# Inverted-bottleneck convolution block and quantised feed-forward block over 32 images

A Trainium2 kernel in raw Bass, and a series of changes to it. Each change is traced through the code, then its result is given.

The kernel processes 32 images as a software pipeline: in iteration `i`, image `a` goes through the expand, depthwise, gating and projection stages, image `b = i - 1` through the feed-forward and shift stages, and image `n = i + 1` through its first normalisation. `schedule` builds one list of steps per iteration, and each of the five engines walks that list and emits only its own part of each step. The tensor engine fills three ring banks of PSUM that `with_ring` deals out, the scalar and vector engines evacuate them into buffers such as `Hm`, `ACC4` and `X`, Pool runs Newton steps for reciprocal square roots, and sync issues the DMAs. Nothing is ordered implicitly between engines: every hand-over in the steps is a semaphore whose wait value, that of `constants_ready` apart, is computed from the image index and a count per image. `at` clamps a negative wait value to zero in the iterations whose index is a Python integer.

## The inputs

The reference program's inputs, by name, type and shape:

~~~text
x: float32 [32, 96, 56, 56]
L0_conv_w_exp: float32 [576, 96]
L0_conv_g1: float32 [576]
L0_conv_b1: float32 [576]
L0_conv_m1: float32 [576]
L0_conv_v1: float32 [576]
L0_conv_w_dw: float32 [576, 1, 3, 3]
L0_conv_g2: float32 [576]
L0_conv_b2: float32 [576]
L0_conv_m2: float32 [576]
L0_conv_v2: float32 [576]
L0_conv_w_se1: float32 [24, 576]
L0_conv_b_se1: float32 [24]
L0_conv_w_se2: float32 [576, 24]
L0_conv_b_se2: float32 [576]
L0_conv_w_proj: float32 [96, 576]
L0_conv_g3: float32 [96]
L0_conv_b3: float32 [96]
L0_conv_m3: float32 [96]
L0_conv_v3: float32 [96]
L0_ffn_W1: float32 [384, 96]
L0_ffn_b1: float32 [384]
L0_ffn_W2: float32 [96, 384]
L0_ffn_b2: float32 [96]
L1_conv_w1: float32 [96, 96]
L1_conv_b1: float32 [96]
L1_conv_w21: float32 [96, 96]
L1_conv_b21: float32 [96]
L1_conv_w22: float32 [96, 96]
L1_conv_b22: float32 [96]
L1_conv_w3: float32 [96, 96]
L1_conv_b3: float32 [96]
L1_conv_gn1_w: float32 [96]
L1_conv_gn1_b: float32 [96]
L1_conv_gn2_w: float32 [96]
L1_conv_gn2_b: float32 [96]
L1_ffn_W1: float32 [384, 96]
L1_ffn_b1: float32 [384]
L1_ffn_W2: float32 [96, 384]
L1_ffn_b2: float32 [96]
~~~

## The kernel

This version passes the check below. Parts that the changes do not touch are left out, as marked.

~~~python
import concourse.bass as bass
from concourse import mybir
fp32, fp16, fp8, i32 = mybir.dt.float32, mybir.dt.float16, mybir.dt.float8e5, mybir.dt.int32
ALU = mybir.AluOpType
ACT = mybir.ActivationFunctionType
NIMG, C, HH, WW = 32, 96, 56, 56
NPOS = HH * WW
ROWS = 7
NT = HH // ROWS
TW = ROWS * WW
MID, SEH = 576, 24
NCH = MID // 128
CW = MID - NCH * 128
NCK = NCH + 1
PW = WW + 2
TAPS = 9
HALF = HH // 2
NT4 = HALF // ROWS
HID, NHC = 4 * C, 4 * C // 128
GP = WW + 1
GLEN = (HH + 2) * GP + 2
SW = ROWS * GP
VR, VW = 32, NPOS // 32
VT = VR // NT
NEWT = 12
RSQRT_SEED = float(0x5F3759DF)
EPS_BN, EPS_LNC, EPS_LNT, EPS_GN = 1e-3, 1e-6, 1e-5, 1e-5
EPS_B = (EPS_LNT, EPS_LNC, EPS_LNT)
RING = 3
def weave(*lists):
    at = [((n + 0.5) / len(x), j, s) for j, x in enumerate(lists) for n, s in enumerate(x)]
    return [s for _, _, s in sorted(at, key=lambda a: a[:2])]
def lagged(first, second, lag):
    out = []
    for t in range(NT + lag):
        if t < NT:
            out += first(t)
        if t >= lag:
            out += second(t - lag)
    return out
def schedule(do_a, do_b, do_next):
    def halves(k):
        return [("dw", k, h, j) for h in range(2) for j in range(TAPS)] if do_a else []
    dw0, dw1, dw2, dw3 = (halves(k) for k in range(NCH))
    dw0 = dw0[TAPS:]
    next_dw = [("dw", 0, 0, j) for j in range(TAPS)] if do_next else []
    silu2 = [[("silu2", k, h) for h in range(2)] if do_a else [] for k in range(NCH)]
    expand = [[("expand", k, t) for t in range(NT)] if do_a else [] for k in range(NCH)]
    expand4 = [("pad4",)] + [("expand4", t) for t in range(NT4)] + [("halo4",)] if do_a else []
    dw4 = [s for t in range(NT4) for s in (("dw4", t), ("dw4_more", t, 3), ("dw4_more", t, 6))] if do_a else []
    se = [("se1",), ("se2",), ("se3",)] if do_a else []
    def ffn(f):
        n = 2 * f
        lags = 3 if f else 5
        return [[("norm", n, t), ("up", f, t)] * (t < NT) + [("quant", f, t - 1)] * (1 <= t <= NT)
                + [("down", f, t - 2)] * (2 <= t <= NT + 1) + [("add", f, t - 3)] * (3 <= t <= NT + 2)
                + ([("center", 1, t - 4)] * (4 <= t <= NT + 3) + [("var", 1, t - 5)] * (t >= 5)) * (f == 0)
                for t in range(NT + lags)]
    b = do_b
    next_ln = lagged(lambda t: [("center_a", t)], lambda t: [("var_a", t)], 1) if do_next else []
    next_expand = lagged(lambda t: [("norm_a", t)], lambda t: [("expand", 0, t)], 1) if do_next else []
    f0 = ffn(0) if b else [[]] * (NT + 5)
    f1 = ffn(1) if b else [[]] * (NT + 3)
    conv1 = lagged(lambda t: [("norm", 1, t)], lambda t: [("conv1", t)], 1)
    combos = [("gelu1", 0)] + [s for t in range(NT) for s in
                               ([("gelu1", t // 2 + 1)] if t % 2 == 0 and t // 2 + 1 < NT // 2 else [])
                               + [("shift", t)] + ([("combo", t - 1)] if t else [])
                               + ([("sum", t - 3)] if t > 2 else [])] \
        + [("combo", NT - 1), ("sum", NT - 3), ("sum", NT - 2), ("sum", NT - 1)]
    ln2 = []
    for t in range(NT + 2):
        ln2 += [("conv3", t)] * (t < NT) + [("center", 2, t - 1)] * (1 <= t <= NT) + [("var", 2, t - 2)] * (t > 1)
    def if_b(*x):
        return list(x) if b else []
    def flat(groups):
        return sum(groups, [])
    out = if_b(("rstd", 0))
    out += weave(expand[1], dw0[:6]) + silu2[0][:1]
    out += weave(flat(f0[:2]), dw0[6:])
    out += silu2[0][1:] + ([("load_x",)] if do_next else [])
    out += weave(flat(f0[2:6]), expand4, dw1[:5])
    out += weave(flat(f0[6:]), dw1[5:12], dw4[:7])
    out += if_b(("rstd", 1))
    out += weave(dw1[12:16], dw4[7:])
    out += weave(conv1 if b else [], dw1[16:], expand[2])
    out += if_b(("gn", 0))
    out += weave(expand[3], dw2[:4])
    out += weave(combos if b else [], dw2[4:17], next_ln)
    out += if_b(("gn", 1))
    out += [("rstd_a",)] if do_next else []
    out += silu2[1] + dw2[17:] + silu2[2][:1] + dw3[:2]
    out += if_b(("gn_weights",))
    out += weave(ln2 if b else [], dw3[2:8])
    out += if_b(("rstd", 2))
    out += silu2[2][1:] + weave(dw3[8:], next_expand)
    out += silu2[3] + f1[0] + se[:1] + f1[1] + se[1:]
    tail = []
    for t in range(NT + 2):
        tail += [("proj", t)] * (t < NT) + [("center", 0, t - 1)] * (1 <= t <= NT) + [("var", 0, t - 2)] * (t > 1)
    tail = weave(tail if do_a else [], flat(f1[2:]))
    return out + tail[:-12] + weave(tail[-12:], next_dw)
USES_RING = ("center_a", "center", "expand", "expand4", "halo4", "dw4", "proj")
def with_ring(steps, before):
    users = list(before)
    out = []
    for s in steps:
        if s[0] in USES_RING:
            prev = users[-RING][:2] if len(users) >= RING else None
            bank = (users[-1][2] + 1) % RING if users else 0
            out.append((s, bank, prev))
            users.append((s, 0, bank))
        elif s[0] == "dw4_more":
            held = [u for u in users[-RING:] if u[0] == ("dw4", s[1])]
            out.append((s, held[0][2], None))
        else:
            out.append((s, None, None))
    return out, [(s, 1, bank) for s, _, bank in users[-RING:]]
def program(nc, x, w, out, s_dram, var_dram_a, var_dram_b):
    sb = nc.alloc_sbuf_tensor
    X = [sb(f"x{n}", [C, NPOS], fp32) for n in range(2)]
    XCA = sb("xc_a", [C, NPOS], fp32)
    Hm = [sb(f"mid{n}", [128, PW * PW], fp32) for n in range(2)]
    ACC = [sb(f"conv{k}", [128, NPOS], fp32) for k in range(NCH)]
    ACC4 = sb("conv4", [128, HALF * WW], fp32)
    SQA = [sb(f"sq_a{n}", [C, TW], fp32) for n in range(2)]
    RA = [sb(f"r_a{n}", [C, TW], fp32) for n in range(2)]
    XCB = sb("xc_b", [C, NPOS], fp32)
    XN8 = sb("xn8", [C, NPOS], fp8)
    G = sb("g", [C, GLEN], fp32)
    SH = [sb(f"shifted{n}", [C, 4, SW], fp32) for n in range(2)]
    n16, n8 = NHC * TW, NHC * TW // 2
    HB = sb("hidden", [128, n16 + n8], fp32)
# ... lines 133 to 137 left out
    T = [buf[0:C, 0:4 * TW].rearrange("p (k v n) -> p k v n", k=2, v=2) for buf in (T0, HB)]
    Y2 = [sb(f"ffn_out{n}", [C, TW], fp16) for n in range(2)]
    SQB = [sb(f"sq_b{n}", [C, TW], fp32) for n in range(2)]
    RB = [sb(f"r_b{n}", [C, TW], fp32) for n in range(2)]
    WEXP = sb("w_exp", [C, MID], fp32)
    BN = sb("bn", [128, 8, NCK], fp32)
    SCB = sb("bn_affine", [128, 4, NCK], fp32)
    WDW = sb("w_dw", [128, NCK, TAPS], fp32)
    BSE2 = sb("b_se2", [128, NCK], fp32)
    WP = sb("w_proj", [128, NCK, C], fp32)
    WPS = sb("w_proj_gated", [128, NCK, C], fp32)
# ... lines 149 to 153 left out
    DG = sb("w_dw_diag", [128, TAPS, 128], fp32)
    CEN = sb("centering", [C, C], fp32)
    MEAN = sb("mean_w", [C, C], fp32)
    ROW = sb("row_select", [C, VR - 1 + C], fp32)
# ... lines 158 to 164 left out
    SUMS = sb("pool_sums", [128, 2 * NCH + NT4], fp32)
    S1 = sb("se_hidden", [SEH, 1], fp32)
    GATE = sb("gate", [128, 3, NCK], fp32)
    V = {th: sb(f"var_{th}", [VR, VW], fp32) for th in "ab"}
    Y = {th: sb(f"rstd_{th}", [VR, VW], fp32) for th in "ab"}
    TMP = {th: sb(f"newton_{th}", [VR, VW], fp32) for th in "ab"}
    ST = sb("bn_stats", [C, NT, 6], fp32)
    GN = sb("gn_small", [C, 12], fp32)
    AG_M, AG_V, MU, DV, EV, GV, GY, GT, GA, GC, GM, B3C = range(12)
    banks = [nc.alloc_psum_tensor(f"bank{n}", [128, 512], fp32) for n in range(4)]
    ring, small = banks[:RING], banks[3]
    PB = nc.alloc_psum_tensor("b_banks", [128, 4, 512], fp32)
    VPS = {"a": small[0:C, 0:VW], "b": small[0:C, 128:128 + VW]}
    SEP1, SEP2 = small[0:SEH, 256:257], small[:, 260:260 + NCK]
    GNP = PB[0:C, 3, 400:404]
    names = """weights_loaded late_loaded constants_ready setup_dve setup_pool
        settled x_loaded centered_a squared_a varsummed_a seed_a rstd_a rstd_stored_a normed_a xplus_a s_stored
        expanded activated1 pads_cleared convolved activated2 convolved4 activated2_4
        se_matmul se_scalar se_vector projected layer0_done
        centered_b squared_b varsummed_b seed_b rstd_b rstd_stored_b normed_b
        up_done up_evacuated biased quantised down_done down_evacuated down_biased ffn_added
        conv1_done conv1_evacuated stats_done gn_vector gn_matmul gn_pool gelu1_done
        combos_done gelus_done pair_added gelus_added w3_scaled conv3_done conv3_added""".split()
    sem = {n: nc.alloc_semaphore(n) for n in names}
    rstd_loaded = {th: [nc.alloc_semaphore(f"rstd_loaded_{th}{n}") for n in range(2)] for th in "ab"}
    s_loaded = [nc.alloc_semaphore(f"s_loaded{n}") for n in range(2)]
    shifted = [nc.alloc_semaphore(f"shifted{n}") for n in range(2)]
    stored = [nc.alloc_semaphore(f"stored{t}") for t in range(NT)]
    N_EXP = NCH * NT + NT4 + 1
    N_ACT1 = NCH * NT + NT4 + 2
    MM0 = (0, NT, 2 * NT + NT4 + 1, 3 * NT + NT4 + 1, 2 * NT)
    ACT0 = (0, NT, 2 * NT + NT4 + 2, 3 * NT + NT4 + 2, 2 * NT)
    N_DW = NCH * 2 * TAPS
    N_SHIFT = 9
    GN_V, GN_P = 7, NEWT + 3
    def at(count):
        return max(count, 0) if isinstance(count, int) else count
    def settle(eng, i):
        if not isinstance(i, int):
            eng.sem_inc(sem["settled"], 1)
    def tile(buf, t, p=C):
        return buf[0:p, t * TW:(t + 1) * TW]
    def mid_rows(n, r, rows, lo=0, hi=128, c=1):
        return Hm[n][lo:hi, :].rearrange("p (h w) -> p h w", w=PW)[:, r:r + rows, c:c + WW]
    def g_rows(r, rows):
        a = (r + 1) * GP + 1
        return G[:, a:a + rows * GP].rearrange("p (h w) -> p h w", w=GP)[:, :, 0:WW]
    def rows(ap):
        return ap.rearrange("p (h w) -> p h w", w=WW)
    def wait_bank(pe, prev, m):
# ... lines 215 to 223 left out
        elif name == "expand":
            k, t = a
            pe.wait_ge(sem["activated1"], at(N_ACT1 * (i + (k == 0)) + ACT0[k] + t + 1))
        elif name == "expand4":
            pe.wait_ge(sem["activated1"], at(N_ACT1 * i + ACT0[NCH] + a[0] + 1))
        elif name == "halo4":
            pe.wait_ge(sem["activated1"], at(N_ACT1 * i + ACT0[NCH] + NT4 + 2))
        elif name == "dw4":
            pe.wait_ge(sem["activated2_4"], at(NT4 * i + a[0] + 1))
        elif name == "proj":
            pe.wait_ge(sem["layer0_done"], at(NT * i + a[0] + 1))
    def gpsimd_newton(y, v, tmp, s, base):
        n = 0
        for _ in range(3):
            for op in range(4):
                if n:
                    nc.gpsimd.wait_ge(sem[s], at(base + n))
                    settle(nc.gpsimd, base)
                if op == 0:
                    ins = nc.gpsimd.tensor_tensor(tmp, y, y, ALU.mult)
                elif op == 1:
                    ins = nc.gpsimd.tensor_tensor(tmp, tmp, v, ALU.mult)
                elif op == 2:
                    ins = nc.gpsimd.tensor_scalar(tmp, tmp, -0.5, 1.5, ALU.mult, ALU.add)
                else:
                    ins = nc.gpsimd.tensor_tensor(y, y, tmp, ALU.mult)
                ins.then_inc(sem[s], 1)
                n += 1
    def vector_seed(y, v, s, base):
        nc.vector.wait_ge(sem[s], at(base + 1))
        nc.vector.tensor_scalar(y.bitcast(i32), v.bitcast(i32), 1, None, ALU.logical_shift_right)\
            .then_inc(sem[s], 1)
        nc.vector.wait_ge(sem[s], at(base + 2))
        nc.vector.tensor_scalar(y.bitcast(i32), y.bitcast(i32), -1.0, RSQRT_SEED, ALU.mult, ALU.add)\
            .then_inc(sem[s], 1)
    def sync_steps(sp, steps, i, parity):
        a, b, n = i, i - 1, i + 1
        XA, XB = X[parity], X[1 - parity]
        has_next = any(s[0][0] == "norm_a" for s in steps)
        def rstd_out(th, base_newton, count, m_norm):
            sp.wait_ge(sem[f"rstd_{th}"], at(base_newton))
            dram = var_dram_a if th == "a" else var_dram_b
            sp.dma_start(dram.rearrange("(r c) -> r c", c=VW), Y[th][:, :])\
                .then_inc(sem[f"rstd_stored_{th}"], 16)
            sp.wait_ge(sem[f"rstd_stored_{th}"], at(16 * count))
            settle(sp, i)
        def rstd_in(th, t, q, norm_before):
            buf = (RA if th == "a" else RB)[t % 2]
            sp.wait_ge(sem[f"normed_{th}"], at(norm_before))
            dram = var_dram_a if th == "a" else var_dram_b
            sp.dma_start(buf[:, :], dram[t * TW:(t + 1) * TW].partition_broadcast(C))\
                .then_inc(rstd_loaded[th][t % 2], 16)
        for (name, *arg), _, _ in steps:
            if name == "load_x":
# ... lines 278 to 289 left out
                t = arg[0]
                rstd_in("a", t, None, NT * n + t - 1 if t >= 2 else 0)
                if t >= 2:
                    store_s(sp, n, t - 2, XA)
                if t == NT - 1:
                    store_s(sp, n, t - 1, XA)
                    store_s(sp, n, t, XA)
            elif name == "rstd":
                L = arg[0]
                q = 3 * b + L
                sp.wait_ge(sem["normed_b"], at(NT * q))
                rstd_out("b", NEWT * (q + 1), q + 1, None)
            elif name == "norm":
                L, t = arg
                rstd_in("b", t, None, NT * (3 * b + L) + t - 1)
            elif name == "shift":
                t = arg[0]
                sp.wait_ge(sem["gelu1_done"], at(NT // 2 * b + min((ROWS * t + ROWS) // (2 * ROWS) + 1, NT // 2)))
                settle(sp, i)
                sp.wait_ge(sem["combos_done"], at(2 * (NT * b + t - 1)))
                a0 = (ROWS * t + 1) * GP + 1
                for g in range(3):
                    d = g - 1
                    for kind, off in enumerate((-d, -d * GP - d, -d * GP, -d * GP + d)):
                        if d == 0:
                            if kind == 0:
                                sp.dma_start(SH[t % 2][32:64, :, :],
                                             G[32:64, a0:a0 + SW].unsqueeze(1).to_broadcast([32, 4, SW]))\
                                    .then_inc(shifted[t % 2], 16)
                            continue
                        sp.dma_start(SH[t % 2][32 * g:32 * g + 32, kind, :],
                                     G[32 * g:32 * g + 32, a0 + off:a0 + off + SW])\
                            .then_inc(shifted[t % 2], 16)
            elif name == "proj":
                t = arg[0]
                if t == 0:
                    sp.wait_ge(sem["s_stored"], at(16 * NT * (a + 1)))
                    settle(sp, i)
                    if has_next:
                        sp.wait_ge(sem["normed_a"], at(NT * (n + 1)))
                    for u in range(2):
                        load_s(sp, a, u)
                elif t + 1 < NT:
                    load_s(sp, a, t + 1)
            elif name == "add" and arg[0] == 1:
                t = arg[1]
                sp.wait_ge(sem["ffn_added"], at(2 * NT * b + NT + t + 1))
                settle(sp, i)
                sp.dma_start(out[b, :, t * TW:(t + 1) * TW], tile(XB, t)).then_inc(stored[t], 16)
    def store_s(sp, n, t, XA):
        sp.wait_ge(sem["xplus_a"], at(NT * n + t + 1))
        settle(sp, n)
        sp.dma_start(s_dram[n, :, t * TW:(t + 1) * TW], tile(XA, t)).then_inc(sem["s_stored"], 16)
    def load_s(sp, a, t):
        sp.wait_ge(sem["layer0_done"], at(NT * a + t - 1 if t >= 2 else 0))
        settle(sp, a)
        sp.dma_start(RA[t % 2][:, :], s_dram[a, :, t * TW:(t + 1) * TW]).then_inc(s_loaded[t % 2], 16)
    def tensor_steps(pe, steps, i, parity):
        a, b, n = i, i - 1, i + 1
        XA, XB = X[parity], X[1 - parity]
        has_next = any(s[0][0] == "norm_a" for s in steps)
        mm = nc.tensor.matmul
        def var_rows(th, t, sq):
            for j in range(VT):
                r = VT * t + j
                last = mm(VPS[th], ROW[:, VR - 1 - r:VR - 1 - r + C], sq[:, j * VW:(j + 1) * VW],
                          start=(r == 0), stop=(r == VR - 1))
            last.then_inc(sem[f"varsummed_{th}"], 1)
        def taps4(bank, t, first):
            for j in range(first, first + 3):
                dy, dx = divmod(j, 3)
                last = mm(ring[bank][:, 0:TW], DG[:, j, :], mid_rows(0, 1 + ROWS * t + dy, ROWS, c=dx),
                          start=(j == 0), stop=(j == TAPS - 1))
            return last
        for (name, *arg), bank, prev in steps:
            if name == "center_a":
                t = arg[0]
                if t == 0:
                    pe.wait_ge(sem["x_loaded"], at(16 * (n + 1)))
                wait_bank(pe, prev, i)
                mm(ring[bank][0:C, 0:TW], CEN[:, :], tile(XA, t), start=True, stop=True)\
                    .then_inc(sem["centered_a"], 1)
            elif name == "var_a":
# ... lines 373 to 386 left out
            elif name == "expand4":
                t = arg[0]
                wait_bank(pe, prev, i)
                for h in range(2):
                    last = mm(ring[bank][CW * h:CW * h + CW, 0:TW], WEXP[:, 128 * NCH:MID],
                              tile(XCA, NT4 * h + t), start=True, stop=True)
                last.then_inc(sem["expanded"], 1)
            elif name == "halo4":
                wait_bank(pe, prev, i)
                for h, r in enumerate((HALF, HALF - 1)):
                    last = mm(ring[bank][CW * h:CW * h + CW, 0:WW], WEXP[:, 128 * NCH:MID],
                              XCA[:, r * WW:(r + 1) * WW], start=True, stop=True)
                last.then_inc(sem["expanded"], 1)
            elif name == "dw4":
                t = arg[0]
                pe.wait_ge(sem["activated1"], at(N_ACT1 * a + ACT0[NCH] + NT4 + 2))
                pe.wait_ge(sem["pads_cleared"], at(2 * (a + 1)))
                wait_bank(pe, prev, i)
                taps4(bank, t, 0)
            elif name == "dw4_more":
                t, j = arg
                last = taps4(bank, t, j)
                if j + 3 == TAPS:
                    last.then_inc(sem["convolved4"], 1)
            elif name == "se1":
                pe.wait_ge(sem["activated2"], at(2 * NCH * (a + 1)))
                pe.wait_ge(sem["activated2_4"], at(NT4 * (a + 1)))
                pe.wait_ge(sem["seed_b"], at(9 * b + 7))
                if has_next:
                    pe.wait_ge(sem["seed_a"], at(3 * n + 1))
                for j in range(2 * NCH + NT4):
                    last = mm(SEP1, SE1[:, min(j // 2, NCH), :], SUMS[:, j:j + 1], start=(j == 0),
                              stop=(j == 2 * NCH + NT4 - 1))
                last.then_inc(sem["se_matmul"], 1)
            elif name == "se2":
                pe.wait_ge(sem["se_scalar"], at(2 * a + 1))
                for k in range(NCK):
                    last = mm(SEP2[:, k:k + 1], SE2[:, 128 * k:128 * k + 128], S1[:, :], start=True, stop=True)
                last.then_inc(sem["se_matmul"], 1)
            elif name == "proj":
                t = arg[0]
# ... lines 428 to 457 left out
            elif name == "up":
# ... lines 459 to 462 left out
                for c in range(NHC):
                    last = mm(PB[:, c, 0:TW], W1Q[:, f, 128 * c:128 * c + 128], tile(XN8, t),
                              start=True, stop=True)
                last.then_inc(sem["up_done"], 1)
            elif name == "down":
                f, t = arg
# ... lines 469 to 471 left out
                for c in range(NHC):
                    last = mm(PB[0:C, 3, 0:TW], W2Q[:, f, c, :], Q8[t % 2][:, c, :],
                              start=(c == 0), stop=(c == NHC - 1))
                last.then_inc(sem["down_done"], 1)
            elif name == "conv1":
                t = arg[0]
# ... lines 478 to 495 left out
            elif name == "combo":
                t = arg[0]
                pe.wait_ge(shifted[t % 2], at(16 * N_SHIFT * (NT // 2 * b + t // 2 + 1)))
                for p in range(2):
                    if t:
# ... lines 501 to 503 left out
                    for v in range(2):
                        last = mm(rows(PB[0:C, 2 * p + v, 0:TW]), WL1[:, 1 + p, :],
                                  SH[t % 2][:, 2 * p + v, :].rearrange("p (h w) -> p h w", w=GP)[:, :, 0:WW],
                                  start=True, stop=True)
                    last.then_inc(sem["combos_done"], 1)
            elif name == "conv3":
                t = arg[0]
# ... lines 511 to 517 left out
    def scalar_steps(act, steps, i, parity):
        a, b, n = i, i - 1, i + 1
        f = nc.scalar.activation
        def center_out(src, xc, sq, s):
            f(xc, src, ACT.Copy)
            f(sq, src, ACT.Square).then_inc(sem[s], 1)
        for (name, *arg), bank, _ in steps:
            if name == "center_a":
                t = arg[0]
                if t == 0:
                    act.wait_ge(sem["expanded"], at(N_EXP * n))
                    act.wait_ge(sem["xplus_a"], at(NT * n))
                act.wait_ge(sem["varsummed_a"], at(NT * n + t - 1))
                act.wait_ge(sem["centered_a"], at(NT * n + t + 1))
                center_out(ring[bank][0:C, 0:TW], tile(XCA, t), SQA[t % 2][:, :], "squared_a")
            elif name == "expand":
                k, t = arg
                m = n if k == 0 else a
                if k == 2:
                    act.wait_ge(sem["convolved4"], at(NT4 * (m + 1)))
                elif t in (0, NT4 - 1):
                    before = N_DW * m + TAPS * 2 * (k - 2) if k == 3 else N_DW * (m - 1) + TAPS * 2 * (k + 2)
                    act.wait_ge(sem["convolved"], at(before + TAPS * (1 if t == 0 else 2)))
                act.wait_ge(sem["expanded"], at(N_EXP * m + MM0[k] + t + 1))
                f(mid_rows(k % 2, 1 + ROWS * t, ROWS), rows(ring[bank][:, 0:TW]), ACT.Silu,
                  scale=SCB[:, 0, k:k + 1], bias=SCB[:, 2, k:k + 1]).then_inc(sem["activated1"], 1)
            elif name == "expand4":
                t = arg[0]
                if t == 0:
                    act.wait_ge(sem["convolved"], at(N_DW * a + 2 * TAPS))
                act.wait_ge(sem["expanded"], at(N_EXP * a + MM0[NCH] + t + 1))
                f(mid_rows(0, 2 + ROWS * t, ROWS), rows(ring[bank][:, 0:TW]), ACT.Silu,
                  scale=SCB[:, 0, NCH:NCK], bias=SCB[:, 2, NCH:NCK]).then_inc(sem["activated1"], 1)
            elif name == "halo4":
                act.wait_ge(sem["expanded"], at(N_EXP * a + MM0[NCH] + NT4 + 1))
                for h, r in enumerate((2 + HALF, 1)):
                    lo, hi = CW * h, CW * h + CW
                    f(mid_rows(0, r, 1, lo, hi), rows(ring[bank][lo:hi, 0:WW]), ACT.Silu,
                      scale=SCB[lo:hi, 0, NCH:NCK], bias=SCB[lo:hi, 2, NCH:NCK])\
                        .then_inc(sem["activated1"], 1)
            elif name == "silu2":
                k, h = arg
                if k == 0 and h == 0:
                    act.wait_ge(sem["se_matmul"], at(2 * a))
                act.wait_ge(sem["convolved"], at(N_DW * a + TAPS * (2 * k + h + 1)))
                acc = ACC[k][:, h * HALF * WW:(h + 1) * HALF * WW]
                f(acc, acc, ACT.Silu, scale=SCB[:, 1, k:k + 1], bias=SCB[:, 3, k:k + 1],
                  accum_out=SUMS[:, 2 * k + h:2 * k + h + 1]).then_inc(sem["activated2"], 1)
            elif name == "dw4_more" and arg[1] + 3 == TAPS:
                t = arg[0]
                if t == 0:
                    act.wait_ge(sem["projected"], at(NT * a))
                    act.wait_ge(sem["se_matmul"], at(2 * a))
                act.wait_ge(sem["convolved4"], at(NT4 * a + t + 1))
                f(tile(ACC4, t, 128), ring[bank][:, 0:TW], ACT.Silu, scale=SCB[:, 1, NCH:NCK],
                  bias=SCB[:, 3, NCH:NCK], accum_out=SUMS[:, 2 * NCH + t:2 * NCH + t + 1])\
                    .then_inc(sem["activated2_4"], 1)
            elif name == "se1":
                act.wait_ge(sem["se_matmul"], at(2 * a + 1))
                f(S1[:, :], SEP1, ACT.Silu, scale=1.0 / NPOS, bias=BSE1[:, :]).then_inc(sem["se_scalar"], 1)
            elif name == "se3":
                act.wait_ge(sem["se_vector"], at(3 * a + 1))
# ... lines 580 to 628 left out
    def vector_steps(dve, steps, i, parity):
        a, b, n = i, i - 1, i + 1
        XA, XB = X[parity], X[1 - parity]
        has_next = any(s[0][0] == "norm_a" for s in steps)
        v = nc.vector
        def seed(th, q, eps):
            dve.wait_ge(sem[f"varsummed_{th}"], at(NT * (q + 1)))
            dve.wait_ge(sem[f"rstd_{th}"], at(NEWT * q))
            dve.wait_ge(sem[f"rstd_stored_{th}"], at(16 * q))
            s = f"seed_{th}"
            v.tensor_scalar(V[th][:, :], VPS[th][0:VR, :], 1.0 / C, eps, ALU.mult, ALU.add).then_inc(sem[s], 1)
            vector_seed(Y[th][:, :], V[th][:, :], s, 3 * q)
        for (name, *arg), bank, _ in steps:
# ... lines 642 to 648 left out
            elif name == "dw":
# ... lines 650 to 652 left out
                src = mid_rows(k % 2, HALF * h + dy, HALF, c=dx)
                acc = rows(ACC[k][:, h * HALF * WW:(h + 1) * HALF * WW])
                before = N_DW * m + TAPS * (2 * k + h)
                if j == 0:
                    dve.wait_ge(sem["activated1"], at(N_ACT1 * m + ACT0[k] + (NT if h else NT4 + 1)))
                    if k == 0:
                        dve.wait_ge(sem["projected"], at(NT * m if h else NT * (m - 1) + NT4))
                    v.tensor_scalar(acc, src, WDW[:, k, j:j + 1], None, ALU.mult).then_inc(sem["convolved"], 1)
                else:
                    dve.wait_ge(sem["convolved"], at(before + j))
                    v.scalar_tensor_tensor(out=acc, in0=src, scalar=WDW[:, k, j:j + 1], in1=acc,
                                           op0=ALU.mult, op1=ALU.add).then_inc(sem["convolved"], 1)
            elif name == "pad4":
                dve.wait_ge(sem["convolved"], at(N_DW * a + 2 * TAPS))
                for h, r in enumerate((1, 2 + HALF)):
                    v.memset(Hm[0][CW * h:CW * h + CW, r * PW:(r + 1) * PW], 0.0)\
                        .then_inc(sem["pads_cleared"], 1)
            elif name == "se2":
                dve.wait_ge(sem["se_matmul"], at(2 * a + 2))
                v.tensor_tensor(GATE[:, 0, :], SEP2, BSE2[:, :], ALU.add).then_inc(sem["se_vector"], 1)
            elif name == "se3":
                dve.wait_ge(sem["se_scalar"], at(2 * a + 2))
                v.tensor_scalar(GATE[:, 2, :], GATE[:, 1, :], 0.5, 0.5, ALU.mult, ALU.add)\
                    .then_inc(sem["se_vector"], 1)
                dve.wait_ge(sem["se_vector"], at(3 * a + 2))
                dve.wait_ge(sem["projected"], at(NT * a))
                v.tensor_tensor(WPS[:, :, :], WP[:, :, :],
                                GATE[:, 2, :].unsqueeze(2).to_broadcast([128, NCK, C]), ALU.mult)\
                    .then_inc(sem["se_vector"], 1)
            elif name == "proj":
                t = arg[0]
                if t == 0 and has_next:
                    dve.wait_ge(sem["s_stored"], at(16 * NT * (n + 1)))
                dve.wait_ge(s_loaded[t % 2], at(16 * (NT // 2 * a + t // 2 + 1)))
                dve.wait_ge(sem["projected"], at(NT * a + t + 1))
                v.scalar_tensor_tensor(out=tile(XA, t), in0=ring[bank][0:C, 0:TW], scalar=B3[:, :],
                                       in1=RA[t % 2][:, :], op0=ALU.add, op1=ALU.add)\
                    .then_inc(sem["layer0_done"], 1)
            elif name == "rstd":
                seed("b", 3 * b + arg[0], EPS_B[arg[0]])
            elif name == "norm":
                L, t = arg
                if L == 1:
                    dve.wait_ge(rstd_loaded["b"][t % 2], at(16 * (NT // 2 * (3 * b + L) + t // 2 + 1)))
                    v.tensor_tensor(tile(XCB, t), tile(XCB, t), RB[t % 2][:, :], ALU.mult)\
                        .then_inc(sem["normed_b"], 1)
                else:
                    dve.wait_ge(sem["up_done"], at(NT * (2 * b + L // 2)))
                    dve.wait_ge(rstd_loaded["b"][t % 2], at(16 * (NT // 2 * (3 * b + L) + t // 2 + 1)))
# ... lines 702 to 704 left out
            elif name == "quant":
# ... lines 706 to 708 left out
                for c in range(NHC):
                    last = v.tensor_scalar(Y16[t % 2][:, c, :], Y16[t % 2][:, c, :], B1Q[:, g, c:c + 1], 0.0,
                                           ALU.add, ALU.max)
                last.then_inc(sem["biased"], 1)
            elif name == "add":
                g, t = arg
# ... lines 715 to 721 left out
            elif name == "conv1":
                t = arg[0]
                dve.wait_ge(sem["conv1_evacuated"], at(NT * b + t + 1))
                v.bn_stats(ST[:, t, :], g_rows(ROWS * t, ROWS)).then_inc(sem["stats_done"], 1)
            elif name == "gn":
                g = arg[0]
                q = 2 * b + g
                base = GN_V * q
                def col(c):
                    return GN[:, c:c + 1]
                def chained(k, ins):
                    ins.then_inc(sem["gn_vector"], 1)
                    dve.wait_ge(sem["gn_vector"], at(base + k))
# ... lines 735 to 762 left out
                v.scalar_tensor_tensor(out=tile(XB, t), in0=PB[0:C, t % 4, 0:TW], scalar=GN[:, B3C:B3C + 1],
                                       in1=tile(XB, t), op0=ALU.add, op1=ALU.add)\
                    .then_inc(sem["conv3_added"], 1)
    def gpsimd_steps(pool, steps, i, parity):
        a, b, n = i, i - 1, i + 1
        XA, XB = X[parity], X[1 - parity]
        g = nc.gpsimd
        for (name, *arg), _, _ in steps:
            if name in ("rstd_a", "rstd"):
                th, q = ("a", n) if name == "rstd_a" else ("b", 3 * b + arg[0])
                pool.wait_ge(sem[f"seed_{th}"], at(3 * (q + 1)))
                gpsimd_newton(Y[th][:, :], V[th][:, :], TMP[th][:, :], f"rstd_{th}", NEWT * q)
            elif name == "norm_a":
                t = arg[0]
                pool.wait_ge(sem["normed_a"], at(NT * n + t + 1))
                g.tensor_tensor(tile(XA, t), tile(XA, t), tile(XCA, t), ALU.add).then_inc(sem["xplus_a"], 1)
            elif name == "gn":
                q = 2 * b + arg[0]
                base = GN_P * q
# ... lines 782 to 786 left out
                def col(c):
                    return GN[:, c:c + 1]
# ... lines 789 to 795 left out
                pool.wait_ge(sem["gn_pool"], at(base + NEWT + 2))
                g.tensor_tensor(col(GC), offset, col(GT), ALU.subtract).then_inc(sem["gn_pool"], 1)
            elif name == "combo":
                t = arg[0]
# ... lines 800 to 822 left out
    def setup_vector(dve):
        v = nc.vector
        count = [0]
        def then(ins):
            count[0] += 1
            ins.then_inc(sem["setup_dve"], 1)
            dve.wait_ge(sem["setup_dve"], count[0])
        then(v.memset(rv, 1.0))
        dve.wait_ge(sem["weights_loaded"], 16 * len(loads))
        pairs = rv[:, 0:2 * NCK].rearrange("p (a k) -> p a k", a=2)
        then(v.tensor_scalar(pairs, BN[:, 3:8:4, :], 1.0, EPS_BN, ALU.mult, ALU.add))
# ... lines 834 to 864 left out
    def setup_gpsimd(pool):
# ... lines 866 to 875 left out
        g.memset(G[:, :], 0.0).then_inc(sem["setup_pool"], 1)
        g.memset(Hm[0][:, :], 0.0).then_inc(sem["setup_pool"], 1)
        g.memset(Hm[1][:, :], 0.0).then_inc(sem["setup_pool"], 1)
        pool.wait_ge(sem["setup_pool"], n_pool_setup)
        g.memset(ROW[:, VR - 1:VR], 1.0).then_inc(sem["late_loaded"], 1)
# ... lines 881 to 890 left out
    def run(eng, steps_of):
        steps_of(eng, parts["first"], -1, 1)
        steps_of(eng, parts["second"], 0, 0)
        steps_of(eng, parts["third"], 1, 1)
        steps_of(eng, parts["loop"], 2, 0)
        with eng.Fori(3, NIMG - 2, 2) as i:
            steps_of(eng, parts["loop"], i, 1)
            steps_of(eng, parts["loop"], i + 1, 0)
        steps_of(eng, parts["last_a"], NIMG - 1, (NIMG - 1) % 2)
        steps_of(eng, parts["last_b"], NIMG, NIMG % 2)
    with nc.Block() as block:
        @block.sync
        def _(sp):
            for dst, src in loads:
                sp.dma_start(dst, src).then_inc(sem["weights_loaded"], 16)
            run(sp, sync_steps)
            for t in range(NT):
                sp.wait_ge(stored[t], 16 * NIMG)
        @block.gpsimd
        def _(pool):
            setup_gpsimd(pool)
            pool.wait_ge(sem["constants_ready"], 1)
            run(pool, gpsimd_steps)
        @block.vector
        def _(dve):
            setup_vector(dve)
            dve.wait_ge(sem["late_loaded"], 1)
            run(dve, vector_steps)
        @block.scalar
        def _(act):
            act.wait_ge(sem["constants_ready"], 1)
            act.wait_ge(sem["late_loaded"], 1)
            run(act, scalar_steps)
        @block.tensor
        def _(pe):
            pe.wait_ge(sem["constants_ready"], 1)
            pe.wait_ge(sem["late_loaded"], 1)
            run(pe, tensor_steps)
def kernel(**inputs):
# ... lines 930 to 933 left out
    def chunks(v):
        full = v[:NCH * 128].reshape(NCH, 128, *v.shape[1:])
        last = np.concatenate([v[NCH * 128:]] * 2)[None]
        return np.ascontiguousarray(np.moveaxis(np.concatenate([full, last]), 0, 1))
# ... lines 938 to 960 left out
    ap = {n: nc.dram_tensor(f"in_{n}", v.shape, fp32, kind="ExternalInput").ap() for n, v in arrays.items()}
    out = nc.dram_tensor("out", (NIMG, C, NPOS), fp32, kind="ExternalOutput").ap()
    s_dram = nc.dram_tensor("x_plus_norm", (NIMG, C, NPOS), fp32).ap()
    var_a = nc.dram_tensor("rstd_row_a", (NPOS,), fp32).ap()
    var_b = nc.dram_tensor("rstd_row_b", (NPOS,), fp32).ap()
# ... lines 966 to 969 left out
~~~

## The check

Each version is built for the chip and then run in the instruction-level simulator with its race detector on. The run must end, and the outputs must be finite and agree with the reference within bounds. A version can fail by a data race (a PSUM bank conflict among them), a semaphore race, a deadlock, NaN or inf, wrong values, a read of memory that it has not written, or a refusal by the build. The simulator fills memory that was never written with NaN and refuses most reads of bytes that still belong to an earlier tile.

## Change 1, to the kernel above

This one passes the check and is taken as given; a later change starts from it.

~~~diff
--- before.py
+++ after.py
@@ -74,31 +74,34 @@
         return list(x) if b else []
     def flat(groups):
         return sum(groups, [])
-    out = if_b(("rstd", 0))
-    out += weave(expand[1], dw0[:6]) + silu2[0][:1]
-    out += weave(flat(f0[:2]), dw0[6:])
+    out = weave(expand[1], dw0[:2]) + silu2[0][:1]
+    out += weave(flat(f0[:4]), dw0[2:])
     out += silu2[0][1:] + ([("load_x",)] if do_next else [])
-    out += weave(flat(f0[2:6]), expand4, dw1[:5])
-    out += weave(flat(f0[6:]), dw1[5:12], dw4[:7])
+    out += weave(flat(f0[4:7]), expand4, dw1[:3])
+    out += weave(flat(f0[7:10]), dw1[3:6], dw4[:3])
+    out += weave(flat(f0[10:]), dw1[6:8], dw4[3:6])
     out += if_b(("rstd", 1))
-    out += weave(dw1[12:16], dw4[7:])
-    out += weave(conv1 if b else [], dw1[16:], expand[2])
+    out += weave(dw1[8:14], dw4[6:])
+    out += weave(conv1 if b else [], dw1[14:], expand[2])
     out += if_b(("gn", 0))
     out += weave(expand[3], dw2[:4])
-    out += weave(combos if b else [], dw2[4:17], next_ln)
+    out += weave(combos if b else [], dw2[4:] + dw3[:4], next_ln)
     out += if_b(("gn", 1))
     out += [("rstd_a",)] if do_next else []
-    out += silu2[1] + dw2[17:] + silu2[2][:1] + dw3[:2]
+    out += silu2[1] + dw3[4:6] + silu2[2]
     out += if_b(("gn_weights",))
-    out += weave(ln2 if b else [], dw3[2:8])
+    half = len(ln2) // 2
+    out += weave(ln2[:half] if b else [], dw3[6:9])
+    out += weave(ln2[half:] if b else [], dw3[9:12], next_expand)
     out += if_b(("rstd", 2))
-    out += silu2[2][1:] + weave(dw3[8:], next_expand)
-    out += silu2[3] + f1[0] + se[:1] + f1[1] + se[1:]
+    out += silu2[3][:1] + dw3[12:]
+    out += silu2[3][1:] + se[:1] + f1[0] + se[1:2] + f1[1] + se[2:] + f1[2]
     tail = []
     for t in range(NT + 2):
         tail += [("proj", t)] * (t < NT) + [("center", 0, t - 1)] * (1 <= t <= NT) + [("var", 0, t - 2)] * (t > 1)
-    tail = weave(tail if do_a else [], flat(f1[2:]))
-    return out + tail[:-12] + weave(tail[-12:], next_dw)
+    tail = weave(tail if do_a else [], flat(f1[3:]))
+    tail = tail[:-16] + weave(tail[-16:], next_dw[:4])
+    return out + tail + ([("rstd", 0)] if do_a else []) + next_dw[4:]
 USES_RING = ("center_a", "center", "expand", "expand4", "halo4", "dw4", "proj")
 def with_ring(steps, before):
     users = list(before)
@@ -195,7 +198,7 @@
     MM0 = (0, NT, 2 * NT + NT4 + 1, 3 * NT + NT4 + 1, 2 * NT)
     ACT0 = (0, NT, 2 * NT + NT4 + 2, 3 * NT + NT4 + 2, 2 * NT)
     N_DW = NCH * 2 * TAPS
-    N_SHIFT = 9
+    N_SHIFT = 5
     GN_V, GN_P = 7, NEWT + 3
     def at(count):
         return max(count, 0) if isinstance(count, int) else count
@@ -296,7 +299,7 @@
                     store_s(sp, n, t, XA)
             elif name == "rstd":
                 L = arg[0]
-                q = 3 * b + L
+                q = 3 * b + L if L else 3 * a
                 sp.wait_ge(sem["normed_b"], at(NT * q))
                 rstd_out("b", NEWT * (q + 1), q + 1, None)
             elif name == "norm":
@@ -308,18 +311,15 @@
                 settle(sp, i)
                 sp.wait_ge(sem["combos_done"], at(2 * (NT * b + t - 1)))
                 a0 = (ROWS * t + 1) * GP + 1
-                for g in range(3):
-                    d = g - 1
-                    for kind, off in enumerate((-d, -d * GP - d, -d * GP, -d * GP + d)):
-                        if d == 0:
-                            if kind == 0:
-                                sp.dma_start(SH[t % 2][32:64, :, :],
-                                             G[32:64, a0:a0 + SW].unsqueeze(1).to_broadcast([32, 4, SW]))\
-                                    .then_inc(shifted[t % 2], 16)
-                            continue
-                        sp.dma_start(SH[t % 2][32 * g:32 * g + 32, kind, :],
-                                     G[32 * g:32 * g + 32, a0 + off:a0 + off + SW])\
-                            .then_inc(shifted[t % 2], 16)
+                buf = SH[t % 2]
+                sp.dma_start(buf[32:64, :, :], G[32:64, a0:a0 + SW].unsqueeze(1).to_broadcast([32, 4, SW]))\
+                    .then_inc(shifted[t % 2], 16)
+                for g, d in ((0, -1), (2, 1)):
+                    sp.dma_start(buf[32 * g:32 * g + 32, 0, :], G[32 * g:32 * g + 32, a0 - d:a0 - d + SW])\
+                        .then_inc(shifted[t % 2], 16)
+                    src = bass.AP(tensor=G, offset=32 * g * GLEN + a0 - d * GP - d,
+                                  ap=[[GLEN, 32], [d, 3], [1, SW]])
+                    sp.dma_start(buf[32 * g:32 * g + 32, 1:4, :], src).then_inc(shifted[t % 2], 16)
             elif name == "proj":
                 t = arg[0]
                 if t == 0:
@@ -689,7 +689,7 @@
                                        in1=RA[t % 2][:, :], op0=ALU.add, op1=ALU.add)\
                     .then_inc(sem["layer0_done"], 1)
             elif name == "rstd":
-                seed("b", 3 * b + arg[0], EPS_B[arg[0]])
+                seed("b", 3 * b + arg[0] if arg[0] else 3 * a, EPS_B[arg[0]])
             elif name == "norm":
                 L, t = arg
                 if L == 1:
@@ -769,7 +769,7 @@
         g = nc.gpsimd
         for (name, *arg), _, _ in steps:
             if name in ("rstd_a", "rstd"):
-                th, q = ("a", n) if name == "rstd_a" else ("b", 3 * b + arg[0])
+                th, q = ("a", n) if name == "rstd_a" else ("b", 3 * b + arg[0] if arg[0] else 3 * a)
                 pool.wait_ge(sem[f"seed_{th}"], at(3 * (q + 1)))
                 gpsimd_newton(Y[th][:, :], V[th][:, :], TMP[th][:, :], f"rstd_{th}", NEWT * q)
             elif name == "norm_a":
~~~

## Change 2, on top of change 1

~~~diff
--- before.py
+++ after.py
@@ -52,7 +52,7 @@
     def ffn(f):
         n = 2 * f
         lags = 3 if f else 5
-        return [[("norm", n, t), ("up", f, t)] * (t < NT) + [("quant", f, t - 1)] * (1 <= t <= NT)
+        return [([("norm", n, t)] * (f == 0) + [("up", f, t)]) * (t < NT) + [("quant", f, t - 1)] * (1 <= t <= NT)
                 + [("down", f, t - 2)] * (2 <= t <= NT + 1) + [("add", f, t - 3)] * (3 <= t <= NT + 2)
                 + ([("center", 1, t - 4)] * (4 <= t <= NT + 3) + [("var", 1, t - 5)] * (t >= 5)) * (f == 0)
                 for t in range(NT + lags)]
@@ -74,15 +74,14 @@
         return list(x) if b else []
     def flat(groups):
         return sum(groups, [])
-    out = weave(expand[1], dw0[:2]) + silu2[0][:1]
-    out += weave(flat(f0[:4]), dw0[2:])
-    out += silu2[0][1:] + ([("load_x",)] if do_next else [])
-    out += weave(flat(f0[4:7]), expand4, dw1[:3])
-    out += weave(flat(f0[7:10]), dw1[3:6], dw4[:3])
-    out += weave(flat(f0[10:]), dw1[6:8], dw4[3:6])
+    out = expand4[:1] + weave(expand4[1:], dw0[:2]) + silu2[0][:1] + dw4[:3]
+    out += weave(flat(f0[:4]), dw0[2:7], dw4[3:9]) + ([("load_x",)] if do_next else [])
+    out += weave(flat(f0[4:6]), dw0[7:], dw4[9:]) + silu2[0][1:]
+    out += weave(flat(f0[6:9]), expand[1])
+    out += weave(flat(f0[9:]), dw1[:4], expand[2][:3])
     out += if_b(("rstd", 1))
-    out += weave(dw1[8:14], dw4[6:])
-    out += weave(conv1 if b else [], dw1[14:], expand[2])
+    out += weave(dw1[4:10], expand[2][3:])
+    out += weave(conv1 if b else [], dw1[10:])
     out += if_b(("gn", 0))
     out += weave(expand[3], dw2[:4])
     out += weave(combos if b else [], dw2[4:] + dw3[:4], next_ln)
@@ -95,13 +94,15 @@
     out += weave(ln2[half:] if b else [], dw3[9:12], next_expand)
     out += if_b(("rstd", 2))
     out += silu2[3][:1] + dw3[12:]
-    out += silu2[3][1:] + se[:1] + f1[0] + se[1:2] + f1[1] + se[2:] + f1[2]
+    norms = [("norm", 2, t) for t in range(NT)] if b else []
+    out += silu2[3][1:] + norms[:2] + se[:1] + norms[2:4] + f1[0] + se[1:2] + f1[1] + norms[4:6] + se[2:] \
+        + f1[2] + norms[6:] + f1[3]
     tail = []
     for t in range(NT + 2):
         tail += [("proj", t)] * (t < NT) + [("center", 0, t - 1)] * (1 <= t <= NT) + [("var", 0, t - 2)] * (t > 1)
-    tail = weave(tail if do_a else [], flat(f1[3:]))
-    tail = tail[:-16] + weave(tail[-16:], next_dw[:4])
-    return out + tail + ([("rstd", 0)] if do_a else []) + next_dw[4:]
+    tail = tail if do_a else []
+    tail = weave(tail[:-6], flat(f1[4:])) + weave(tail[-6:], next_dw[:2])
+    return out + tail + ([("rstd", 0)] if do_a else []) + next_dw[2:]
 USES_RING = ("center_a", "center", "expand", "expand4", "halo4", "dw4", "proj")
 def with_ring(steps, before):
     users = list(before)
@@ -195,8 +196,8 @@
     stored = [nc.alloc_semaphore(f"stored{t}") for t in range(NT)]
     N_EXP = NCH * NT + NT4 + 1
     N_ACT1 = NCH * NT + NT4 + 2
-    MM0 = (0, NT, 2 * NT + NT4 + 1, 3 * NT + NT4 + 1, 2 * NT)
-    ACT0 = (0, NT, 2 * NT + NT4 + 2, 3 * NT + NT4 + 2, 2 * NT)
+    MM0 = [k and k * NT + NT4 + 1 for k in range(NCH)] + [NT]
+    ACT0 = [k and k * NT + NT4 + 2 for k in range(NCH)] + [NT]
     N_DW = NCH * 2 * TAPS
     N_SHIFT = 5
     GN_V, GN_P = 7, NEWT + 3
@@ -358,7 +359,7 @@
         def taps4(bank, t, first):
             for j in range(first, first + 3):
                 dy, dx = divmod(j, 3)
-                last = mm(ring[bank][:, 0:TW], DG[:, j, :], mid_rows(0, 1 + ROWS * t + dy, ROWS, c=dx),
+                last = mm(ring[bank][:, 0:TW], DG[:, j, :], mid_rows(1, 1 + ROWS * t + dy, ROWS, c=dx),
                           start=(j == 0), stop=(j == TAPS - 1))
             return last
         for (name, *arg), bank, prev in steps:
@@ -533,10 +534,10 @@
             elif name == "expand":
                 k, t = arg
                 m = n if k == 0 else a
-                if k == 2:
+                if k == 1:
                     act.wait_ge(sem["convolved4"], at(NT4 * (m + 1)))
                 elif t in (0, NT4 - 1):
-                    before = N_DW * m + TAPS * 2 * (k - 2) if k == 3 else N_DW * (m - 1) + TAPS * 2 * (k + 2)
+                    before = N_DW * m + TAPS * 2 * (k - 2) if k else N_DW * (m - 1) + TAPS * 2 * 2
                     act.wait_ge(sem["convolved"], at(before + TAPS * (1 if t == 0 else 2)))
                 act.wait_ge(sem["expanded"], at(N_EXP * m + MM0[k] + t + 1))
                 f(mid_rows(k % 2, 1 + ROWS * t, ROWS), rows(ring[bank][:, 0:TW]), ACT.Silu,
@@ -544,15 +545,15 @@
             elif name == "expand4":
                 t = arg[0]
                 if t == 0:
-                    act.wait_ge(sem["convolved"], at(N_DW * a + 2 * TAPS))
+                    act.wait_ge(sem["convolved"], at(N_DW * a))
                 act.wait_ge(sem["expanded"], at(N_EXP * a + MM0[NCH] + t + 1))
-                f(mid_rows(0, 2 + ROWS * t, ROWS), rows(ring[bank][:, 0:TW]), ACT.Silu,
+                f(mid_rows(1, 2 + ROWS * t, ROWS), rows(ring[bank][:, 0:TW]), ACT.Silu,
                   scale=SCB[:, 0, NCH:NCK], bias=SCB[:, 2, NCH:NCK]).then_inc(sem["activated1"], 1)
             elif name == "halo4":
                 act.wait_ge(sem["expanded"], at(N_EXP * a + MM0[NCH] + NT4 + 1))
                 for h, r in enumerate((2 + HALF, 1)):
                     lo, hi = CW * h, CW * h + CW
-                    f(mid_rows(0, r, 1, lo, hi), rows(ring[bank][lo:hi, 0:WW]), ACT.Silu,
+                    f(mid_rows(1, r, 1, lo, hi), rows(ring[bank][lo:hi, 0:WW]), ACT.Silu,
                       scale=SCB[lo:hi, 0, NCH:NCK], bias=SCB[lo:hi, 2, NCH:NCK])\
                         .then_inc(sem["activated1"], 1)
             elif name == "silu2":
@@ -663,9 +664,9 @@
                     v.scalar_tensor_tensor(out=acc, in0=src, scalar=WDW[:, k, j:j + 1], in1=acc,
                                            op0=ALU.mult, op1=ALU.add).then_inc(sem["convolved"], 1)
             elif name == "pad4":
-                dve.wait_ge(sem["convolved"], at(N_DW * a + 2 * TAPS))
+                dve.wait_ge(sem["convolved"], at(N_DW * a))
                 for h, r in enumerate((1, 2 + HALF)):
-                    v.memset(Hm[0][CW * h:CW * h + CW, r * PW:(r + 1) * PW], 0.0)\
+                    v.memset(Hm[1][CW * h:CW * h + CW, r * PW:(r + 1) * PW], 0.0)\
                         .then_inc(sem["pads_cleared"], 1)
             elif name == "se2":
                 dve.wait_ge(sem["se_matmul"], at(2 * a + 2))
~~~

This moves the packed fifth chunk from `Hm[0]` to `Hm[1]`, ahead of chunk 1, and issues the second FFN's norms ahead of its `up` steps. Two things are to be checked: whether the new waits order all reads and writes of `Hm[0]` and `Hm[1]`, with `MM0` and `ACT0` matching issue order, and whether each `dw4` keeps its ring bank until its last `dw4_more`.

Image `a` now issues chunk 0, then the packed chunk, then chunks 1 to 3. `activated1` takes 8, then 4 + 2, then 8 each, so the starts are 0, 14, 22, 30 and 8 for the packed one, which is `ACT0`; `expanded` takes one for `halo4`, giving 0, 13, 21, 29 and 8, which is `MM0`. In `Hm[1]`, `pad4` and `expand4` wait `convolved` for 72a, every `dw` of earlier images. Chunk 1 waits `convolved4` for the four tiles that `taps4` reads, and chunk 3 waits for chunk 1's counts, 72a + 27 and 72a + 36. In `Hm[0]`, chunk 2 waits for 72a + 9 and 72a + 18, and the next chunk 0 for chunk 2's counts. Every overwrite follows the reads.

Tile 0's three `dw4` steps stand together. Tiles 1 and 2 are woven with `f0[:4]`, which has no `center`, since those begin in group 4. Tile 3's steps fall at 1/6, 1/2 and 5/6, and the `center` steps of `f0[4:6]` at 5.5/13 and 11.5/13. One ring user intervenes, so `users[-RING:]` still holds the tile and its bank is not dealt out again.

Verdict: it passes the check.

Result: the version passed the check.

## Change 3, to the kernel above

~~~diff
--- before.py
+++ after.py
@@ -97,8 +97,9 @@
     tail = []
     for t in range(NT + 2):
         tail += [("proj", t)] * (t < NT) + [("center", 0, t - 1)] * (1 <= t <= NT) + [("var", 0, t - 2)] * (t > 1)
-    tail = weave(tail if do_a else [], flat(f1[2:]))
-    return out + tail[:-12] + weave(tail[-12:], next_dw)
+    tail = weave(tail if do_a else [], flat(f1[3:]))
+    tail = tail[:-16] + weave(tail[-16:], next_dw[:4])
+    return out + tail + ([("rstd", 0)] if do_a else []) + next_dw[4:]
 USES_RING = ("center_a", "center", "expand", "expand4", "halo4", "dw4", "proj")
 def with_ring(steps, before):
     users = list(before)
@@ -296,7 +297,7 @@
                     store_s(sp, n, t, XA)
             elif name == "rstd":
                 L = arg[0]
-                q = 3 * b + L
+                q = 3 * b + L if L else 3 * a
                 sp.wait_ge(sem["normed_b"], at(NT * q))
                 rstd_out("b", NEWT * (q + 1), q + 1, None)
             elif name == "norm":
~~~

This weaves `f1[3:]` into the tail, spreads four `next_dw` steps over its last sixteen, appends `("rstd", 0)`, and changes that step's index in `sync_steps`. Two things are to be checked: whether every group of `f1` is still issued exactly once, and whether `sync_steps`, `vector_steps` and `gpsimd_steps` run `("rstd", 0)` once per image with one index.

`ffn(1)` builds eleven groups. The line `out += silu2[3] + f1[0] + se[:1] + f1[1] + se[1:]` issues groups 0 and 1, and the tail takes `f1[3:]`. Group 2, with `("norm", 2, 2)`, `("up", 1, 2)`, `("quant", 1, 1)` and `("down", 1, 0)`, is never issued. That is a fault, but `f1` is used only for a `b` image, so it begins at `i` = 1.

`("rstd", 0)` still heads the list under `if_b` and is now also appended under `do_a`, so it runs twice per image. Sync takes `3 * a`, while `seed` and Pool keep `3 * b + arg[0]`. Image 0 is `a` at `i` = 0, where `b` is -1 and that index is -3. Pool's wait on `seed_b` is `3 * (q + 1)` = -6, which `at` turns into 0. `gpsimd_newton` therefore starts with `tensor_tensor(tmp, y, y, ALU.mult)` on `Y["b"]`, held by no seed.

The vector engine reaches its seed of that buffer only behind its eight `proj` steps, each waiting on `projected`, and no earlier iteration has a `b` stage. Pool reads `Y["b"]` before anything has written it, one iteration before the missing group matters.

Verdict: it reads memory that it has not written, or goes out of bounds.

Result: the version read memory that it had not written, or went out of bounds.

~~~text
RuntimeError: Attempt to read data for sbuf tensor rstd_b (id: 62) accessed memory that's uninitialized
~~~

## Change 4, on top of change 2

~~~diff
--- before.py
+++ after.py
@@ -534,10 +534,10 @@
             elif name == "expand":
                 k, t = arg
                 m = n if k == 0 else a
-                if k == 1:
+                if k == 2:
                     act.wait_ge(sem["convolved4"], at(NT4 * (m + 1)))
                 elif t in (0, NT4 - 1):
-                    before = N_DW * m + TAPS * 2 * (k - 2) if k else N_DW * (m - 1) + TAPS * 2 * 2
+                    before = N_DW * m + TAPS * 2 * (k - 2) if k == 3 else N_DW * (m - 1) + TAPS * 2 * (k + 2)
                     act.wait_ge(sem["convolved"], at(before + TAPS * (1 if t == 0 else 2)))
                 act.wait_ge(sem["expanded"], at(N_EXP * m + MM0[k] + t + 1))
                 f(mid_rows(k % 2, 1 + ROWS * t, ROWS), rows(ring[bank][:, 0:TW]), ACT.Silu,
~~~

This makes `expand` of chunk 2 wait on `convolved4` and chunk 1 on `convolved`, with the previous image's count for chunk 1. Two things are to be checked: whether chunk 1 overwrites `Hm[1]` only after the tensor engine's `taps4` reads of it have finished, and whether chunk 2 overwrites `Hm[0]` only after the vector engine's chunk 0 `dw` reads have finished.

The last tap of each `dw4` tile increments `convolved4`, and on the scalar engine the last `dw4_more` of tile `t` waits for `NT4 * a + t + 1`. `dw4[9:]`, which ends with tile 3, stands in the list ahead of `weave(flat(f0[6:9]), expand[1])`, so that engine has already waited for 4a + 4 when it meets chunk 1. The Trainium skill, on its page "PSUM — Partial Sum Buffer", states that ScalarE's queue is strict FIFO and that matmuls complete in program order. The `taps4` reads of `Hm[1]` are therefore finished. Chunk 1's own wait reaches 72(a - 1) + 54 + 18 = 72a, chunk 3 of the previous image, which `expand4` has waited for too.

Chunk 2's wait on `convolved4` does not cover all the reads of `Hm[0]`. Its readers in image `a` before chunk 2 are the 18 `dw` steps of chunk 0, which bring `convolved` to 72a + 18. The second `silu2` of chunk 0 waits for `N_DW * a + TAPS * (2 * k + h + 1)`, with `k` 0 and `h` 1 exactly that count. `silu2[0][1:]` ends the line before `expand[1]`, hence before `expand[2][:3]` on the same FIFO engine, so chunk 2 writes `Hm[0]` only after those reads.

Verdict: it passes the check.

Result: the version passed the check.
